# Quantum-circuit token embedding, self-attention and a top-two expert feed-forward layer

A Trainium2 kernel in raw Bass, and a series of changes to it. Each change is traced through the code, then its result is given.

The kernel gathers circuit angles per token, evaluates Pauli-string expectation values on the vector and gpsimd engines, and runs one attention layer per batch across all engines with PSUM banks `b0` to `b7`. Each normalised token row is scattered twice by the gpsimd engine into the DRAM buffer `routed`, one region of rows per expert, and pad rows carrying `NO_TOKEN` close each region. The vector engine then builds the table `t_i`, which names for each block of 128 rows its expert, its first row and the first block of that expert. In the expert phase the sync engine loads blocks into the four slots of `xb`, the tensor and scalar engines run the two projections, and the vector engine scales the result into `y`. The gpsimd engine adds each block into `out` by an indirect DMA; explicit semaphores such as `pads_out`, `scattered`, `block_in`, `share_done` and `added` order every step.

## The inputs

The reference program's inputs, by name, type and shape:

~~~text
x: int32 [8, 512]
L0_tok_quantum_params: float32 [8000, 3, 6, 2]
L0_tok_post_w: float32 [192, 6]
L0_tok_post_b: float32 [192]
L0_attn_W_qkv: float32 [192, 576]
L0_attn_b_qkv: float32 [576]
L0_ffn_Wg: float32 [192, 8]
L0_ffn_W1: float32 [8, 192, 384]
L0_ffn_b1: float32 [8, 384]
L0_ffn_W2: float32 [8, 384, 192]
L0_ffn_b2: float32 [8, 192]
~~~

## The kernel

This version passes the check below. Parts that the changes do not touch are left out, as marked.

~~~python
import itertools
import math
from contextlib import ExitStack
import numpy as np
import concourse.bass as bass
from concourse import mybir
ALU = mybir.AluOpType
ACT = mybir.ActivationFunctionType
AX = mybir.AxisListType
F32 = mybir.dt.float32
I32 = mybir.dt.int32
U32 = mybir.dt.uint32
BF16 = mybir.dt.bfloat16
QUBITS = 6
LAYERS = 3
ANGLES = LAYERS * QUBITS * 2
EPS = 1e-5
ROUNDER = 1.5 * 2.0 ** 23
TWO_PI_HIGH = 6.28125
TWO_PI_LOW = 2 * math.pi - TWO_PI_HIGH
PI_BELOW = 3.1415925
REDUCED = 10
TABLES_READY = 24
X_DONE = 52
CHAIN = 43
Z_SUPPORT = [list(range(1, QUBITS))] + [list(range(q + 1)) for q in range(1, QUBITS)]
X_SUPPORT = [[q, q + 1] for q in range(QUBITS - 1)] + [[QUBITS - 1, 0, 1]]
PAULI_CODE = {"I": 0, "Z": 1, "X": 2, "Y": 3}
# ... lines 29 to 42 left out
def table_place(choice):
    names, sign = pauli_string(choice)
    low = sum(PAULI_CODE[names[k]] * 4 ** k for k in range(3))
    high = sum(PAULI_CODE[names[3 + k]] * 4 ** k for k in range(3))
    return low + (0 if sign > 0 else 64), high
# ... lines 48 to 83 left out
Z_STRINGS = at
PAIRS = QUBITS - 1
X_STRINGS = 9 * PAIRS + 27
def gather_products(eng, out, tables, n, shape, names, support, base, strides, log):
    def place(index):
        return table_place([(j, names[i]) for j, i in zip(support, index)])
# ... lines 90 to 99 left out
def build(nc, token_ids, angles, emb_w, qkv_w, gate_w, up_w, down_w, down_b, out):
    P = 128
    TOKENS = token_ids.shape[0] * token_ids.shape[1]
    BATCHES, SEQ = token_ids.shape
    D = qkv_w.shape[1] // 3
    D0, D1 = P, D - P
    K1 = D1 + 1
    TILES = SEQ // P
    T = TOKENS // P
    E = gate_w.shape[1]
    HID = up_w.shape[1] // E
    HC = HID // P
    SCALE = 1.0 / math.sqrt(D)
    REGION = TOKENS + P
    PAD_ROW = E * REGION
    WIDTH = D + 5
    NO_TOKEN = 1.0e6
    UNROLL = 4
    ROWS_KEPT = 3
    BLOCKS = -(-(2 * TOKENS // P + E - 1) // UNROLL) * UNROLL
    EV_STRIDE = P // TILES
    routed = nc.dram_tensor("routed", (PAD_ROW + P, WIDTH), F32, kind="Internal").ap()
# ... lines 122 to 125 left out
    with ctx:
        def sb(name, shape, dt=F32):
            return ctx.enter_context(nc.sbuf_tensor(name, shape, dt))
        def bank(name):
            return ctx.enter_context(nc.psum_tensor(name, [P, 512], F32))
        def sem(name):
            return ctx.enter_context(nc.semaphore(name))
# ... lines 133 to 185 left out
        def behind_circuit(pattern, **sizes):
            size = int(np.prod(list(sizes.values())))
            view = z_flat[:, taken[0]:taken[0] + size].rearrange(pattern, **sizes)
            taken[0] += size
            return view
# ... lines 191 to 237 left out
        skip = sb("skip", [P, E])
        ge = sb("ge", [P, E, BLOCKS])
        ge_w = sb("ge_w", [P, E - 1, BLOCKS])
        t_exp = sb("t_exp", [P, BLOCKS])
        t_row = sb("t_row", [P, BLOCKS])
        t_first = sb("t_first", [P, BLOCKS])
        t_i = sb("t_i", [P, 3, BLOCKS], I32)
        xb = sb("xb", [P, UNROLL, WIDTH])
        xbt0 = sb("xbt0", [P, P])
        xbt1 = sb("xbt1", [K1, P])
        hid = sb("hid", [P, 2, HID])
        hid_t = sb("hid_t", [P, HID])
        share = sb("share", [P, UNROLL])
        share_w = sb("share_w", [P, UNROLL, 2])
        dest = sb("dest", [P, UNROLL], I32)
        y_raw = sb("y_raw", [P, 2, D])
        y = sb("y", [P, UNROLL, D])
        b0, b1, b2, b3, b4, b5, b6, b7 = [bank(f"bank{i}") for i in range(8)]
# ... lines 256 to 308 left out
        table_done = sem("table_done")
        pads_out = sem("pads_out")
        block_in = [sem(f"block_in{i}") for i in range(UNROLL)]
        xbt_done = sem("xbt_done")
# ... lines 313 to 316 left out
        ht_copied = sem("ht_copied")
        share_done = sem("share_done")
        y_mm = sem("y_mm")
        y_read = sem("y_read")
        y_done = sem("y_done")
        added = [sem(f"added{i}") for i in range(UNROLL)]
        passed = sem("passed")
        def hold(eng):
            eng.sem_inc(passed, 1)
        block = ctx.enter_context(nc.Block())
        @block.sync
        def _(sp):
            sp.dma_start(ids[:, :, :], ids_view).then_inc(ids_in, 16)
            sp.dma_start(wqkv0[:, :], qkv_w[0:P, :]).then_inc(small_in, 16)
            sp.dma_start(wqkv1[:, :], qkv_w[P:D + 1, :]).then_inc(small_in, 16)
            sp.dma_start(wz[:, :, :], emb_w.rearrange("p (j d) -> p j d", j=TILES)).then_inc(small_in, 16)
            sp.dma_start(wg0[:, :], gate_w[0:P, :]).then_inc(small_in, 16)
            sp.dma_start(wg1[:, :], gate_w[P:D, :]).then_inc(small_in, 16)
            sp.dma_start(up0[:, :], up_w[0:P, :]).then_inc(up_in, 16)
            sp.dma_start(up1[:, :], up_w[P:D + 1, :]).then_inc(up_in, 16)
            sp.wait_ge(const_done, 1)
            sp.dma_start(routed[PAD_ROW:PAD_ROW + P, :], pad_rows[:, :]).then_inc(pads_out, 16)
            sp.wait_ge(ev_done, 1)
            sp.dma_start(down, down_w).then_inc(down_in, 16)
            sp.dma_start(down_bias, down_b.partition_broadcast(P)).then_inc(down_in, 16)
            with sp.Fori(0, BATCHES) as b:
                sp.wait_ge(h2_done, b * TILES + TILES)
                sp.dma_start(out_view[bass.ds(b, 1)].rearrange("o p f -> (o p) f"),
                             hres[:, bass.ds(b * TILES, TILES), :].rearrange("p j d -> p (j d)")).then_inc(h2_out, 16)
            sp.wait_ge(count_copied, 2)
            for e in range(E):
                rows = sp.value_load(count_i[0:1, e:e + 1], min_val=0, max_val=TOKENS)
                sp.dma_start(routed[bass.ds(rows + e * REGION, P), :], pad_rows[:, :]).then_inc(pads_out, 16)
            sp.wait_ge(pads_out, 16 * E + 16)
            sp.wait_ge(scattered, 16 * 2 * T)
            sp.wait_ge(table_done, 1)
            for n in range(UNROLL):
                row = sp.value_load(t_i[0:1, 1, n:n + 1], min_val=0, max_val=PAD_ROW)
                sp.dma_start(xb[:, n, :], routed[bass.ds(row, P), :]).then_inc(block_in[n], 16)
            with sp.Fori(0, BLOCKS // UNROLL - 1) as it:
                for n in range(UNROLL):
                    row = sp.value_load(t_i[0:1, 1, bass.ds((it + 1) * UNROLL + n, 1)], min_val=0, max_val=PAD_ROW)
                    sp.wait_ge(xbt_done, it * UNROLL + n + 1)
                    sp.wait_ge(share_done, (it * UNROLL + n) * 2 + 2)
                    sp.dma_start(xb[:, n, :], routed[bass.ds(row, P), :]).then_inc(block_in[n], 16)
            sp.wait_ge(h2_out, 16 * BATCHES)
            for n in range(UNROLL):
                sp.wait_ge(added[n], 16 * (BLOCKS // UNROLL))
        @block.gpsimd
        def _(pool):
            steps = [0]
            def step(instruction):
                steps[0] += 1
                instruction.then_inc(pool_step, 1)
            def join():
                pool.wait_ge(pool_step, steps[0])
            step(pool.memset(pad_rows[:, :], 0.0))
            join()
            pool.memset(pad_rows[:, WIDTH - 1:WIDTH], NO_TOKEN).then_inc(const_done, 1)
            pool.wait_ge(ids_in, 16)
            for t in range(T):
                b, j = divmod(t, TILES)
                pool.indirect_dma_start(out=theta[:, t, :], out_offset=None, in_=angles,
                                        in_offset=bass.IndirectOffsetOnAxis(ids[:, b, j:j + 1], 0)
                                        ).then_inc(angles_in, 16)
            step(pool.memset(ident[:, :], 0.0))
            step(pool.memset(ones[:, :], 1.0))
            step(pool.memset(minus_half[:, :], -0.5))
            step(pool.memset(ones_b[:, :], 1.0))
            step(pool.memset(so_far[:, :], 0.0))
            step(pool.iota(tok_i[:, :], [[SEQ, BATCHES], [1, TILES]], base=0, channel_multiplier=TILES))
            step(pool.iota(blk_i[:, :], [[1, BLOCKS]], base=0, channel_multiplier=0))
            step(pool.iota(exp_i[:, :], [[1, E]], base=0, channel_multiplier=0))
            join()
            step(pool.affine_select(out=ident[:, :], in_=ident[:, :], compare_op=ALU.not_equal, fill=1.0, base=0,
                                    pattern=[[-1, P]], channel_multiplier=1))
            step(pool.affine_select(out=before_f[:, :], in_=ones[:, :], compare_op=ALU.is_gt, fill=0.0, base=0,
                                    pattern=[[1, P]], channel_multiplier=-1))
# ... lines 395 to 398 left out
            step(pool.tensor_copy(before[:, :], before_f[:, :]))
            step(pool.tensor_scalar(region_f[:, :], exp_f[:, :], float(REGION), None, ALU.mult))
            join()
            pool.tensor_copy(exp_f[:, :], exp_i[:, :]).then_inc(const_done, 1)
            xsteps = [0]
            def xstep(instruction):
                xsteps[0] += 1
                instruction.then_inc(x_step, 1)
            def xjoin():
                pool.wait_ge(x_step, xsteps[0])
# ... lines 409 to 422 left out
            by3 = x_str[:, :, :].rearrange("p (a b) t -> p a b t", b=3)
            xstep(pool.tensor_tensor(x_sum[:, :, :], by3[:, :, 0], by3[:, :, 1], ALU.add))
            xjoin()
            xstep(pool.tensor_tensor(x_sum[:, :, :], x_sum[:, :, :], by3[:, :, 2], ALU.add))
            xjoin()
            xstep(pool.tensor_tensor(x_sum[:, 0:3 * PAIRS], x_sum[:, 0:3 * PAIRS],
# ... lines 429 to 432 left out
            sum_by3 = x_sum[:, :, :].rearrange("p (a b) t -> p a b t", b=3)
            xstep(pool.tensor_tensor(x_sum2[:, :, :], sum_by3[:, :, 0], sum_by3[:, :, 1], ALU.add))
            xjoin()
            xstep(pool.tensor_tensor(x_sum2[:, :, :], x_sum2[:, :, :], sum_by3[:, :, 2], ALU.add))
            xjoin()
            xstep(pool.tensor_copy(x_exp[:, 0:PAIRS], x_sum2[:, 0:PAIRS]))
            xstep(pool.tensor_tensor(x_sum2[:, PAIRS:], x_sum2[:, PAIRS:], rzy[:, PAIRS], ALU.mult))
            xjoin()
            xstep(pool.tensor_tensor(x_exp[:, PAIRS], x_sum2[:, PAIRS], x_sum2[:, PAIRS + 1], ALU.add))
            xjoin()
            xstep(pool.tensor_tensor(x_exp[:, PAIRS], x_exp[:, PAIRS], x_sum2[:, PAIRS + 2], ALU.add))
            assert xsteps[0] == X_DONE, xsteps
            def copy_ev(b):
                if not (isinstance(b, int) and b == 0):
                    pool.wait_ge(evt_done, b)
                pool.tensor_copy(ev_b[:, :], ev[:, bass.ds(b * TILES, TILES), :].rearrange("p j e -> p (j e)")
                                 ).then_inc(ev_copied, 1)
            def rstd1(b):
                pool.wait_ge(var1_done, b + 1)
                pool.tensor_tensor(rs1[:, :], ve1[:, :], minus_half[:, :], ALU.pow).then_inc(rs1_done, 1)
            def rstd2(b, s):
                pool.wait_ge(var2_done, b * TILES + s + 1)
                pool.tensor_tensor(rs2[:, s % 2:s % 2 + 1], ve2[:, s % 2:s % 2 + 1], minus_half[:, 0:1], ALU.pow
                                   ).then_inc(rs2_done, 1)
            def scatter(b, kept):
                pool.wait_ge(slot_done, b + 1)
                hold(pool)
                for j in range(TILES):
                    for k in range(2):
                        pool.indirect_dma_start(out=routed, out_offset=bass.IndirectOffsetOnAxis(
                            slot[:, kept, k, j:j + 1], 0), in_=x2[:, kept, j, :], in_offset=None).then_inc(scattered, 16)
                pool.wait_ge(scattered, (b + 1) * (16 * 2 * TILES))
                pool.sem_inc(rows_free, 1)
            pool.sem_inc(rows_free, ROWS_KEPT - 1)
            pool.wait_ge(ev_done, 1)
            copy_ev(0)
            rstd1(0)
            def batch(b, kept, first=False, last=False):
                if not last:
                    copy_ev(b + 1)
                rstd2(b, 0)
                if not last:
                    rstd1(b + 1)
                rstd2(b, 1)
                rstd2(b, 2)
                rstd2(b, 3)
                if not first:
                    scatter(b - 1, (kept - 1) % ROWS_KEPT)
            batch(0, 0, first=True)
            with pool.Fori(0, (BATCHES - 2) // ROWS_KEPT) as i:
                for k in range(ROWS_KEPT):
                    batch(ROWS_KEPT * i + k + 1, (k + 1) % ROWS_KEPT)
            batch(BATCHES - 1, (BATCHES - 1) % ROWS_KEPT, last=True)
            scatter(BATCHES - 1, (BATCHES - 1) % ROWS_KEPT)
            pool.wait_ge(h2_out, 16 * BATCHES)
            pool.wait_ge(table_done, 1)
            with pool.Fori(0, BLOCKS // UNROLL) as it:
                for n in range(UNROLL):
                    m = it * UNROLL + n
                    first_of_expert = pool.value_load(t_i[0:1, 2, bass.ds(m, 1)], min_val=0, max_val=BLOCKS)
                    pool.wait_ge(y_done, m + 1)
                    for k in range(UNROLL):
                        pool.wait_ge(added[k], (first_of_expert + (UNROLL - 1 - k)) // UNROLL * 16)
                    hold(pool)
                    pool.indirect_dma_start(out=out_rows, out_offset=bass.IndirectOffsetOnAxis(dest[:, n:n + 1], 0),
                                            in_=y[:, n, :], in_offset=None, bounds_check=TOKENS - 1,
                                            oob_is_err=False, compute_op=ALU.add).then_inc(added[n], 16)
        @block.vector
        def _(dve):
            steps = [0]
            def step(instruction):
                steps[0] += 1
                instruction.then_inc(dve_step, 1)
            def join():
                dve.wait_ge(dve_step, steps[0])
            step(dve.memset(ev[:, :, :], 0.0))
            step(dve.memset(half_pi[:, :], math.pi / 2))
            dve.memset(xt1[D1:K1, :], 1.0)
            dve.memset(xbt1[D1:K1, :], 1.0)
            step(dve.memset(bloch[:, :, 0, :], 1.0))
            join()
            step(dve.memset(ev[:, :, QUBITS:QUBITS + 1], 1.0))
            dve.wait_ge(angles_in, 16 * T)
            step(dve.tensor_scalar(turns[:, :, :], theta[:, :, :], 1 / (2 * math.pi), ROUNDER, ALU.mult, ALU.add))
            join()
            step(dve.tensor_scalar(turned[:, :, :], turns[:, :, :], ROUNDER, TWO_PI_HIGH, ALU.subtract, ALU.mult))
            step(dve.tensor_scalar(folded[:, :, :], turns[:, :, :], ROUNDER, TWO_PI_LOW, ALU.subtract, ALU.mult))
            join()
            step(dve.tensor_tensor(theta[:, :, :], theta[:, :, :], turned[:, :, :], ALU.subtract))
            join()
            step(dve.tensor_tensor(theta[:, :, :], theta[:, :, :], folded[:, :, :], ALU.subtract))
            join()
            step(dve.tensor_scalar(turned[:, :, :], theta[:, :, :], PI_BELOW, -PI_BELOW, ALU.min, ALU.max))
# ... lines 526 to 528 left out
            def sin_of(layer, gate):
                first = (layer * QUBITS * 2) + gate
                return sine[:, first:first + 2 * QUBITS - 1:2, :]
            def cos_of(layer, gate):
                first = (layer * QUBITS * 2) + gate
                return cosine[:, first:first + 2 * QUBITS - 1:2, :]
# ... lines 535 to 538 left out
            step(dve.tensor_copy(ry[:, :, 0, :], cos_of(1, 0)))
            step(dve.tensor_scalar(ry[:, :, 1, :], sin_of(1, 0), -1.0, None, ALU.mult))
            step(dve.tensor_tensor(rzy[:, :, 0, :], cos_of(1, 1), cos_of(1, 0), ALU.mult))
            step(dve.tensor_scalar(rzy[:, :, 1, :], sin_of(1, 1), -1.0, None, ALU.mult))
            step(dve.tensor_tensor(rzy[:, :, 2, :], cos_of(1, 1), sin_of(1, 0), ALU.mult))
            join()
# ... lines 545 to 553 left out
            join()
            step(dve.tensor_scalar(tables[:, 64:128], tables[:, 0:64], -1.0, None, ALU.mult))
            join()
            assert steps[0] == TABLES_READY, steps
            def times_qubit(result, at, q, factors, first, n):
                step(dve.tensor_tensor(result[:, at:at + 2 * n].rearrange("p (a b) t -> p a b t", a=2),
                                       ry[:, q].unsqueeze(2).to_broadcast([P, 2, n, T]),
                                       factors[:, first:first + n].unsqueeze(1).to_broadcast([P, 2, n, T]), ALU.mult))
# ... lines 562 to 581 left out
            for q in range(QUBITS):
                k = 2 ** len(Z_SUPPORT[q])
                step(dve.tensor_reduce(z_exp[:, q], z_str[:, Z_BLOCK[q]:Z_BLOCK[q] + k].rearrange("p k t -> p t k"),
                                       AX.X, ALU.add))
            join()
            step(dve.tensor_tensor(z_exp[:, :, :], z_exp[:, :, :], cos_of(2, 0), ALU.mult))
# ... lines 588 to 597 left out
            dve.wait_ge(sw_done, 2)
            dve.tensor_scalar(score_w0[:, :], b0[:, 0:D + 1], SCALE, None, ALU.mult)
            dve.tensor_scalar(score_w1[:, :], b1[0:K1, 0:D + 1], SCALE, None, ALU.mult).then_inc(wt_copied, 1)
            base = steps[0]
            class Chain:
                def __init__(self, per):
                    self.per, self.start, self.n = per, 0, 0
                def begin(self, b):
                    self.start, self.n = b * self.per + base, 0
                def step(self, instruction):
                    self.n += 1
                    instruction.then_inc(dve_step, 1)
                def join(self):
                    dve.wait_ge(dve_step, self.start + self.n)
                def join_held(self):
                    self.join()
                    hold(dve)
                def end(self):
                    assert self.n == self.per, self.n
            chain = Chain(CHAIN)
            def emb_copy(b, half):
                dve.wait_ge(emb_done, 2 * b + half + 1)
                dve.tensor_copy(hres[:, bass.ds(b * TILES + 2 * half, 2), :],
                                b0[:, 0:2 * D].rearrange("p (j d) -> p j d", j=2)).then_inc(emb_copied, 1)
            def stats1(b):
                dve.wait_ge(emb_copied, 2 * b + 2)
                hold(dve)
                for j in range(TILES):
                    chain.step(dve.bn_stats(bn1[:, j, :], hres[:, bass.ds(b * TILES + j, 1), :].rearrange("p o d -> p (o d)")))
                chain.join_held()
                for j in range(TILES):
                    chain.step(dve.bn_aggr(mv1[:, j, :], bn1[:, j, :]))
                chain.join()
                dve.tensor_scalar(ve1[:, :], mv1[:, :, 1], EPS, None, ALU.add).then_inc(var1_done, 1)
            def norm1(b):
                dve.wait_ge(rs1_done, b + 1)
                if not (isinstance(b, int) and b == 0):
                    dve.wait_ge(xt_done, b)
                for j in range(TILES):
                    last = dve.tensor_scalar(x1[:, j, :], hres[:, bass.ds(b * TILES + j, 1), :].rearrange(
                        "p o d -> p (o d)"), mv1[:, j, 0:1], rs1[:, j:j + 1], ALU.subtract, ALU.mult)
                last.then_inc(x1_done, 1)
            def norm2(b, kept, s):
                i = b * TILES + s
                dve.wait_ge(rs2_done, i + 1)
                dve.tensor_scalar(x2[:, kept, s, 0:D], hres[:, bass.ds(i, 1), :].rearrange("p o d -> p (o d)"),
                                  mv2[:, s % 2, 0:1], rs2[:, s % 2:s % 2 + 1], ALU.subtract, ALU.mult
                                  ).then_inc(x2_done, 1)
            def val_copy(b, half):
                dve.wait_ge(val_done, 2 * b + half + 1)
                dve.tensor_copy(val[:, 2 * half:2 * half + 2, :],
                                b0[:, 0:2 * D].rearrange("p (j d) -> p j d", j=2)).then_inc(val_copied, 1)
            def row_max(b, s):
                i = b * TILES + s
                dve.wait_ge(score_done, i + 1)
                if not (isinstance(b, int) and b == 0 and s < 2):
                    dve.wait_ge(exp_done, i - 1)
                dve.tensor_reduce(nmax[:, s % 2:s % 2 + 1], (b4, b5)[s % 2][:, :], AX.X, ALU.max, negate=True
                                  ).then_inc(max_done, 1)
            def pt_copy(b, s):
                dve.wait_ge(pt_done, b * TILES + s + 1)
                dve.tensor_copy(prob_t[:, s % 2, :], b6[:, :]).then_inc(pt_copied, 1)
            def residual(b, s):
# ... lines 661 to 665 left out
                row = hres[:, bass.ds(i, 1), :].rearrange("p o d -> p (o d)")
                dve.scalar_tensor_tensor(row, b7[:, 0:D], rinv[:, c:c + 1], row, ALU.mult, ALU.add).then_inc(h2_done, 1)
                dve.wait_ge(h2_done, i + 1)
                hold(dve)
# ... lines 670 to 672 left out
                chain.join()
                dve.tensor_scalar(ve2[:, c:c + 1], mv2[:, c, 1:2], EPS, None, ALU.add).then_inc(var2_done, 1)
            def logit_copy(b):
                dve.wait_ge(logit_done, b * TILES + TILES)
                dve.tensor_copy(logit[:, :, :].rearrange("p j e -> p (j e)"),
                                b1[:, 256:256 + TILES * E]).then_inc(logit_copied, 1)
# ... lines 679 to 705 left out
            def rank_copy(b):
                dve.wait_ge(rank_done, b + 1)
                dve.tensor_tensor(rank[:, :], b1[:, 288:288 + E], region_f[:, :], ALU.add).then_inc(rank_copied, 1)
            def route_b(b, par):
                dve.wait_ge(gap_exp, b + 1)
# ... lines 711 to 714 left out
                chain.step(dve.tensor_tensor(x2[:, par, :, D + 3], x2[:, par, :, D + 2], gap_e[:, :], ALU.mult))
                chain.step(dve.tensor_tensor(so_far[:, :], so_far[:, :], here[:, :], ALU.add))
                dve.wait_ge(rank_copied, b + 1)
                chain.step(dve.tensor_tensor(place[:, :, :], ahead[:, :, :],
                                             rank[:, :].unsqueeze(1).to_broadcast([P, TILES, E]), ALU.add))
                chain.join()
                chain.step(dve.tensor_tensor(slot_e[:, :, :, :], mask[:, :, :, :],
                                             place[:, :, :].unsqueeze(1).to_broadcast([P, 2, TILES, E]), ALU.mult))
                chain.join()
                chain.step(dve.tensor_reduce(slot_f[:, :, :], slot_e[:, :, :, :], AX.X, ALU.add))
                chain.join()
                dve.tensor_copy(slot[:, par, :, :], slot_f[:, :, :]).then_inc(slot_done, 1)
# ... lines 727 to 736 left out
            val_copy(0, 1)
            def batch(b, kept, first=False, last=False):
                before_kept = (kept - 1) % ROWS_KEPT
                chain.begin(b)
                if not first:
                    dve.wait_ge(rows_free, b)
                for s in range(TILES):
# ... lines 744 to 747 left out
                    elif not first:
                        norm2(b - 1, before_kept, TILES - 1)
                    if s == 1 and not last:
                        emb_copy(b + 1, 1)
                    pt_copy(b, s)
                    if s == 1 and not first:
                        logit_copy(b - 1)
                    if s == 0 and not last:
                        emb_copy(b + 1, 0)
                    if s == 1 and not last:
                        stats1(b + 1)
                    if s == 2 and not first:
                        rank_copy(b - 1)
                    if s == 2 and not last:
                        norm1(b + 1)
                    residual(b, s)
                    if s == 1 and not first:
                        route_a(b - 1, before_kept)
                    if s == 3 and not first:
                        route_b(b - 1, before_kept)
                if not last:
# ... lines 769 to 786 left out
            dve.wait_ge(count_copied, 2)
            chain.step(dve.tensor_scalar(count[:, :], count[:, :], float(P - 1), None, ALU.add))
            chain.join()
            chain.step(dve.tensor_copy(nblk_i[:, :], count[:, :]))
            chain.join()
            chain.step(dve.tensor_scalar(nblk_i[:, :], nblk_i[:, :], 7, None, ALU.arith_shift_right))
            chain.join()
            chain.step(dve.tensor_copy(nblk[:, :], nblk_i[:, :]))
            chain.join()
            chain.step(dve.tensor_copy(cum[:, 0, :], nblk[:, :]))
            chain.step(dve.tensor_scalar(skip[:, :], nblk[:, :], -float(P), float(REGION), ALU.mult, ALU.add))
            chain.join()
            c = 0
            for shift in (1, 2, 4):
                chain.step(dve.tensor_copy(cum[:, 1 - c, 0:shift], cum[:, c, 0:shift]))
                chain.step(dve.tensor_tensor(cum[:, 1 - c, shift:E], cum[:, c, shift:E], cum[:, c, 0:E - shift], ALU.add))
                chain.join()
                c = 1 - c
            chain.step(dve.tensor_tensor(ge[:, :, :], blk[:, :].unsqueeze(1).to_broadcast([P, E, BLOCKS]),
                                         cum[:, c, :].unsqueeze(2).to_broadcast([P, E, BLOCKS]), ALU.is_ge))
            chain.join()
            past = ge[:, 0:E - 1, :]
            chain.step(dve.tensor_reduce(t_exp[:, :], past.rearrange("p e m -> p m e"), AX.X, ALU.add))
            for values, result in ((skip, t_row), (nblk, t_first)):
                chain.step(dve.tensor_tensor(ge_w[:, :, :], past, values[:, 0:E - 1].unsqueeze(2).to_broadcast(
                    [P, E - 1, BLOCKS]), ALU.mult))
                chain.join()
                chain.step(dve.tensor_reduce(result[:, :], ge_w[:, :, :].rearrange("p e m -> p m e"), AX.X, ALU.add))
                chain.join()
            chain.step(dve.scalar_tensor_tensor(t_row[:, :], blk[:, :], float(P), t_row[:, :], ALU.mult, ALU.add))
            chain.join()
            chain.step(dve.tensor_scalar(t_row[:, :], t_row[:, :], -float(PAD_ROW), None, ALU.add))
            chain.join()
            chain.step(dve.tensor_tensor(ge_w[:, 0, :], t_row[:, :], ge[:, E - 1, :], ALU.mult))
            chain.join()
            chain.step(dve.tensor_tensor(t_row[:, :], t_row[:, :], ge_w[:, 0, :], ALU.subtract))
            chain.join()
            chain.step(dve.tensor_scalar(t_row[:, :], t_row[:, :], float(PAD_ROW), None, ALU.add))
            chain.join()
            dve.tensor_copy(t_i[:, 0, :], t_exp[:, :])
            dve.tensor_copy(t_i[:, 2, :], t_first[:, :])
            dve.tensor_copy(t_i[:, 1, :], t_row[:, :]).then_inc(table_done, 1)
            def share_of(m, n, round_of):
                dve.wait_ge(block_in[n], round_of * 16)
                dve.scalar_tensor_tensor(share_w[:, n, :], xb[:, n, D:D + 2], t_exp[:, bass.ds(m, 1)],
                                         xb[:, n, D + 2:D + 4], ALU.is_equal, ALU.mult,
                                         accum_out=share[:, n:n + 1]).then_inc(share_done, 1)
                dve.tensor_copy(dest[:, n:n + 1], xb[:, n, D + 4:D + 5]).then_inc(share_done, 1)
            def ht_copy(m):
                dve.wait_ge(ht_done, m + 1)
                dve.tensor_copy(hid_t[:, :], b3[:, 0:HID]).then_inc(ht_copied, 1)
            def finish(m, n, e):
                dve.wait_ge(y_mm, m + 1)
                dve.tensor_tensor(y_raw[:, n % 2, :], (b5, b6)[n % 2][:, 0:D],
                                  down_bias[:, bass.ds(e * D, D)], ALU.add).then_inc(y_read, 1)
                dve.wait_ge(y_read, m + 1)
                dve.wait_ge(share_done, m * 2 + 2)
                dve.tensor_scalar(y[:, n, :], y_raw[:, n % 2, :], share[:, n:n + 1], None, ALU.mult
                                  ).then_inc(y_done, 1)
            dve.wait_ge(down_in, 32)
            dve.wait_ge(table_done, 1)
            share_of(0, 0, 1)
            def expert_block(m, n, it, more, first):
                e = dve.value_load(t_i[0:1, 0, bass.ds(m, 1)], min_val=0, max_val=E - 1)
                ht_copy(m)
                if more:
                    if not (first and n < UNROLL - 1):
                        dve.wait_ge(added[(n + 1) % UNROLL], (it + (n + 1) // UNROLL) * 16)
                    share_of(m + 1, (n + 1) % UNROLL, it + 1 + (n + 1) // UNROLL)
                finish(m, n, e)
            rounds = BLOCKS // UNROLL
            for n in range(UNROLL):
                expert_block(n, n, 0, True, True)
            with dve.Fori(1, rounds - 1) as it:
                for n in range(UNROLL):
                    expert_block(it * UNROLL + n, n, it, True, False)
            for n in range(UNROLL):
                expert_block((rounds - 1) * UNROLL + n, n, rounds - 1, n < UNROLL - 1, False)
        @block.scalar
        def _(act):
            act.wait_ge(dve_step, REDUCED)
            act.activation(sine[:, :, :], turned[:, :, :].rearrange("p t f -> p f t"), ACT.Sin).then_inc(trig_done, 1)
            act.wait_ge(dve_step, REDUCED + 1)
            act.activation(cosine[:, :, :], folded[:, :, :].rearrange("p t f -> p f t"), ACT.Sin,
                           bias=half_pi[:, 0:1], scale=-1.0).then_inc(trig_done, 1)
            def evt_copy(b):
                act.wait_ge(evt_done, b + 1)
                act.copy(ev_t[:, :], b2[:, 0:P]).then_inc(evt_copied, 1)
            def xt_copy(b):
                act.wait_ge(xt_done, b + 1)
                act.copy(xt0[:, :], b2[:, :])
                act.copy(xt1[0:D1, :], b3[0:D1, :]).then_inc(xt_copied, 1)
            def tq_copy(b):
                act.wait_ge(tq_done, b + 1)
                act.copy(tq0[:, :], b2[:, :])
                act.copy(tq1[:, :], b3[0:K1, :]).then_inc(tq_copied, 1)
            def softmax(b, s):
                i = b * TILES + s
                act.wait_ge(max_done, i + 1)
                if not (isinstance(b, int) and b == 0 and s < 2):
                    act.wait_ge(h2_done, i - 1)
                act.activation(prob[:, s % 2, :], (b4, b5)[s % 2][:, :], ACT.Exp, bias=nmax[:, s % 2:s % 2 + 1],
                               accum_out=rsum[:, s % 2:s % 2 + 1]).then_inc(exp_done, 1)
            def x2t_copy(b, s):
                act.wait_ge(x2t_done, b * TILES + s + 1)
                act.copy(x2t0[:, :], b1[:, 0:P])
                act.copy(x2t1[:, :], b1[0:D1, P:2 * P]).then_inc(x2t_copied, 1)
            def gap_exponent(b):
                act.wait_ge(gap_done, b + 1)
                act.activation(gap_e[:, :], gap[:, :], ACT.Exp).then_inc(gap_exp, 1)
            evt_copy(0)
            xt_copy(0)
            tq_copy(0)
            def batch(b, first=False, last=False):
                softmax(b, 0)
                if not last:
# ... lines 903 to 924 left out
            def xbt_copy(m):
                act.wait_ge(xbt_done, m + 1)
                act.copy(xbt0[:, :], b0[:, 0:P])
                act.copy(xbt1[0:D1, :], b0[0:D1, P:2 * P]).then_inc(xbt_copied, 1)
            def gelu(m, n):
                act.wait_ge(up_done, m + 1)
                act.activation(hid[:, n % 2, :], (b1, b2)[n % 2][:, 0:HID], ACT.Gelu).then_inc(gelu_done, 1)
            xbt_copy(0)
            with act.Fori(0, BLOCKS // UNROLL - 1) as it:
                for n in range(UNROLL):
                    gelu(it * UNROLL + n, n)
                    xbt_copy(it * UNROLL + n + 1)
            for n in range(UNROLL):
                gelu(BLOCKS - UNROLL + n, n)
                if n < UNROLL - 1:
                    xbt_copy(BLOCKS - UNROLL + n + 1)
        @block.tensor
        def _(pe):
# ... lines 943 to 951 left out
            for dst, cols in ((b0, slice(0, P)), (b1, slice(P, D + 1))):
                m = cols.stop - cols.start
                pe.matmul(dst[0:m, 0:D + 1], wqk_t0[:, 0, cols], wqk_t0[:, 1, :], start=True, stop=False)
                pe.matmul(dst[0:m, 0:D + 1], wqk_t1[:, 0, cols], wqk_t1[:, 1, :], start=False, stop=True
                          ).then_inc(sw_done, 1)
            pe.wait_ge(wt_copied, 5)
            def ev_transpose(b):
                pe.wait_ge(ev_copied, b + 1)
                if not (isinstance(b, int) and b == 0):
                    pe.wait_ge(tq_copied, b)
                pe.transpose(b2[:, 0:P], ev_b[:, :], ident[:, :]).then_inc(evt_done, 1)
            def embed(b, half):
                if half == 0:
                    pe.wait_ge(evt_copied, b + 1)
                    if not (isinstance(b, int) and b == 0):
                        pe.wait_ge(val_copied, 2 * b)
                else:
                    pe.wait_ge(emb_copied, 2 * b + 1)
                for j in range(2):
                    mm = pe.matmul(b0[:, j * D:(j + 1) * D], ev_t[:, :], wz[:, 2 * half + j, :], start=True, stop=True)
                mm.then_inc(emb_done, 1)
            def x_transposes(b):
                pe.wait_ge(x1_done, b + 1)
                for j in range(TILES):
                    pe.transpose(b2[:, j * P:(j + 1) * P], x1[:, j, 0:P], ident[:, :])
                    mm = pe.transpose(b3[0:D1, j * P:(j + 1) * P], x1[:, j, P:D], ident[:, :])
                mm.then_inc(xt_done, 1)
            def score_factor(b):
                pe.wait_ge(xt_copied, b + 1)
                for dst, cols in ((b2, slice(0, P)), (b3, slice(P, D + 1))):
                    m = cols.stop - cols.start
                    pe.matmul(dst[0:m, :], score_w0[:, cols], xt0[:, :], start=True, stop=False)
                    mm = pe.matmul(dst[0:m, :], score_w1[:, cols], xt1[:, :], start=False, stop=True)
                mm.then_inc(tq_done, 1)
# ... lines 986 to 995 left out
            def scores(b, s):
                i = b * TILES + s
                if s == 0:
                    pe.wait_ge(tq_copied, b + 1)
                if not (isinstance(b, int) and b == 0 and s < 2):
                    pe.wait_ge(exp_done, i - 1)
                t = slice(s * P, (s + 1) * P)
                dst = (b4, b5)[s % 2]
                pe.matmul(dst[:, :], tq0[:, t], xt0[:, :], start=True, stop=False)
                pe.matmul(dst[:, :], tq1[:, t], xt1[:, :], start=False, stop=True).then_inc(score_done, 1)
            def p_transposes(b, s):
                i = b * TILES + s
                pe.wait_ge(exp_done, i + 1)
                if not (isinstance(b, int) and b == 0 and s == 0):
                    pe.wait_ge(pt_copied, i)
                for k in range(TILES):
                    mm = pe.transpose(b6[:, k * P:(k + 1) * P], prob[:, s % 2, k * P:(k + 1) * P], ident[:, :])
                mm.then_inc(pt_done, 1)
# ... lines 1014 to 1024 left out
            def x2_transposes(b, kept, s):
                pe.wait_ge(x2_done, b * TILES + s + 1)
                if s == 0 and not (isinstance(b, int) and b == 0):
                    pe.wait_ge(logit_copied, b)
                if s == 1 and not (isinstance(b, int) and b == 0):
                    pe.wait_ge(rank_copied, b)
                pe.transpose(b1[:, 0:P], x2[:, kept, s, 0:P], ident[:, :])
                pe.transpose(b1[0:D1, P:2 * P], x2[:, kept, s, P:D], ident[:, :]).then_inc(x2t_done, 1)
            def gate(b, s):
                pe.wait_ge(x2t_copied, b * TILES + s + 1)
                dst = b1[:, 256 + s * E:256 + (s + 1) * E]
                pe.matmul(dst, x2t0[:, :], wg0[:, :], start=True, stop=False)
                pe.matmul(dst, x2t1[:, :], wg1[:, :], start=False, stop=True).then_inc(logit_done, 1)
            def ranks(b):
                pe.wait_ge(mask_done, b + 1)
                pe.matmul(b1[:, 288:288 + E], before[:, :], here_b[:, :], start=True, stop=False)
                pe.matmul(b1[:, 288:288 + E], ones_b[:, :], so_far[:, :], start=False, stop=True).then_inc(rank_done, 1)
            ev_transpose(0)
            embed(0, 0)
# ... lines 1044 to 1048 left out
            values(0, 1)
            def batch(b, kept, first=False, last=False):
                scores(b, 1)
                if not last:
# ... lines 1053 to 1098 left out
            def block_transposes(m, n, round_of):
                pe.wait_ge(block_in[n], round_of * 16)
                pe.transpose(b0[:, 0:P], xb[:, n, 0:P], ident[:, :])
                pe.transpose(b0[0:D1, P:2 * P], xb[:, n, P:D], ident[:, :]).then_inc(xbt_done, 1)
            def up_proj(m, n):
                e = pe.value_load(t_i[0:1, 0, bass.ds(m, 1)], min_val=0, max_val=E - 1)
                pe.wait_ge(xbt_copied, m + 1)
                dst = (b1, b2)[n % 2][:, 0:HID]
                pe.matmul(dst, xbt0[:, :], up0[:, bass.ds(e * HID, HID)], start=True, stop=False)
                pe.matmul(dst, xbt1[:, :], up1[:, bass.ds(e * HID, HID)], start=False, stop=True).then_inc(up_done, 1)
            def hid_transposes(m, n):
                pe.wait_ge(gelu_done, m + 1)
                for c in range(HC):
                    mm = pe.transpose(b3[:, c * P:(c + 1) * P], hid[:, n % 2, c * P:(c + 1) * P], ident[:, :])
                mm.then_inc(ht_done, 1)
            def down_proj(m, n, first):
                e = pe.value_load(t_i[0:1, 0, bass.ds(m, 1)], min_val=0, max_val=E - 1)
                pe.wait_ge(ht_copied, m + 1)
                if not (first and n < 2):
                    pe.wait_ge(y_read, m - 1)
                for c in range(HC):
                    mm = pe.matmul((b5, b6)[n % 2][:, 0:D], hid_t[:, c * P:(c + 1) * P],
                                   down[:, bass.ds(e * (HC * D) + c * D, D)], start=(c == 0), stop=(c == HC - 1))
                mm.then_inc(y_mm, 1)
# ... lines 1123 to 1127 left out
            block_transposes(1, 1, 1)
            def expert_block(m, n, it, ahead1, ahead2, first):
                hid_transposes(m, n)
                if ahead1:
                    up_proj(m + 1, n + 1)
                if ahead2:
                    block_transposes(m + 2, (n + 2) % UNROLL, it + 1 + (n + 2) // UNROLL)
                down_proj(m, n, first)
# ... lines 1136 to 1143 left out
def kernel(x, L0_tok_quantum_params, L0_tok_post_w, L0_tok_post_b, L0_attn_W_qkv, L0_attn_b_qkv, L0_ffn_Wg,
# ... lines 1145 to 1170 left out
    for name in arrays:
        arrays[name] = np.ascontiguousarray(arrays[name])
        aps.append(nc.dram_tensor(name, arrays[name].shape, mybir.dt.from_np(arrays[name].dtype),
                                  kind="ExternalInput").ap())
    out = nc.dram_tensor("out", (x.shape[0], x.shape[1], embed), F32, kind="ExternalOutput").ap()
# ... lines 1176 to 1179 left out
~~~

## The check

Each version is built for the chip and then run in the instruction-level simulator with its race detector on. The run must end, and the outputs must be finite and agree with the reference within bounds. A version can fail by a data race (a PSUM bank conflict among them), a semaphore race, a deadlock, NaN or inf, wrong values, a read of memory that it has not written, or a refusal by the build. The simulator fills memory that was never written with NaN and refuses most reads of bytes that still belong to an earlier tile.

## Change 1, to the kernel above

~~~diff
--- before.py
+++ after.py
@@ -347,7 +347,7 @@
             for e in range(E):
                 rows = sp.value_load(count_i[0:1, e:e + 1], min_val=0, max_val=TOKENS)
                 sp.dma_start(routed[bass.ds(rows + e * REGION, P), :], pad_rows[:, :]).then_inc(pads_out, 16)
-            sp.wait_ge(pads_out, 16 * E + 16)
+            sp.wait_ge(pads_out, 16 * E)
             sp.wait_ge(scattered, 16 * 2 * T)
             sp.wait_ge(table_done, 1)
             for n in range(UNROLL):
~~~

The change lowers the `pads_out` count that the sync engine awaits before its first loads of `xb` from `16 * E + 16` to `16 * E`. Two things are to be checked: whether every write of `pad_rows` into `routed` has landed before `xb` is loaded from those rows, and whether the waits on `scattered` and `table_done` order any pad write that the `pads_out` count leaves open.

One DMA writes `routed[PAD_ROW:PAD_ROW + P, :]`, and the loop over `e` issues E more pad writes, each with `.then_inc(pads_out, 16)`. The E + 1 transfers total 16 * E + 16. The sync engine has no earlier wait on `pads_out`, so all of them may be in flight together. The Trainium skill, page "DMA: Bandwidth & Descriptors", states that HWDGE completion is not FIFO per issuing engine. Any E of the transfers can therefore supply 16 * E, with the `PAD_ROW` write among them or left out, and one write stays open.

`scattered` counts the gpsimd row scatters, and `table_done` marks the vector engine's copy into `t_i`. Neither counts a pad write. The first loads into `xb[:, n, :]` take P rows of `routed`, and an expert's last block runs past its own rows into its pad unless its row count is a multiple of P.

No wait that counts the open write stands ahead of such a load. Which transfers met the count is ambiguous, a semaphore race, and a chip can load rows whose pad contents have not landed.

Verdict: it fails with a semaphore race.

Result: the version failed with a semaphore race.

~~~text
SemaphoreRace: SP (I-217) waits for semaphore $154 pads_out >= 128, which can be met by SP (I-61) (incremented it to 16), SP (I-102) (incremented it to 32), SP (I-118) (incremented it to 48), SP (I-134) (incremented it to 64), SP (I-150) (incremented it to 80), SP (I-166) (incremented it to 96), SP (I-182) (incremented it to 112), SP (I-198) (incremented it to 128) and also by SP (I-102) (incremented it to 32), SP (I-118) (incremented it to 48), SP (I-134) (incremented it to 64), SP (I-150) (incremented it to 80), SP (I-166) (incremented it to 96), SP (I-182) (incremented it to 112), SP (I-198) (incremented it to 128), SP (I-214) (incremented it to 144): on hardware the wait may pass after either.
~~~

## Change 2, to the kernel above

~~~diff
--- before.py
+++ after.py
@@ -840,12 +840,12 @@
                 dve.tensor_tensor(y_raw[:, n % 2, :], (b5, b6)[n % 2][:, 0:D],
                                   down_bias[:, bass.ds(e * D, D)], ALU.add).then_inc(y_read, 1)
                 dve.wait_ge(y_read, m + 1)
-                dve.wait_ge(share_done, m * 2 + 2)
-                dve.tensor_scalar(y[:, n, :], y_raw[:, n % 2, :], share[:, n:n + 1], None, ALU.mult
+                dve.tensor_scalar(y[:, n % 2, :], y_raw[:, n % 2, :], share[:, n:n + 1], None, ALU.mult
                                   ).then_inc(y_done, 1)
             dve.wait_ge(down_in, 32)
             dve.wait_ge(table_done, 1)
             share_of(0, 0, 1)
+            share_of(1, 1, 1)
             def expert_block(m, n, it, more, first):
                 e = dve.value_load(t_i[0:1, 0, bass.ds(m, 1)], min_val=0, max_val=E - 1)
                 ht_copy(m)
~~~

The change makes `finish` write `y[:, n % 2, :]`, drops its wait on `share_done`, and adds `share_of(1, 1, 1)` ahead of the expert blocks. Two things are to be checked: whether the slice `y[:, n, :]` that the gpsimd DMA reads is the one `finish` wrote for that block, and whether the write of `share[:, n:n + 1]` has completed before `finish` reads it.

`finish` now fills slices 0 and 1 of `y`, while the gpsimd DMA still takes `in_=y[:, n, :]`. For n = 2 and 3 that slice is not the block's result, which is a fault. The first such DMA follows `pool.wait_ge(y_done, m + 1)` with m = 2, so three calls of `finish` come before it.

Between the write of `share[:, n:n + 1]` and its use stand other vector instructions and the wait on `y_read`. The Trainium skill, page "VectorE: DVE Perf Modes", says one intervening instruction removes the stale read.

`expert_block(0, 0, 0, True, True)` calls `share_of(1, 1, 1)` again, ahead of `finish(0, 0, e)`. Each call adds 2 to `share_done`, so the two opening calls already bring it to 4. The sync engine reloads `xb[:, 1, :]` for block 5 once `xbt_done` is 2, reached with `block_transposes(1, 1, 1)`, and `share_done` is (0 + 1) * 2 + 2 = 4. The repeated call waits only for 16 on `block_in[1]`, met by the first load. Its read of `xb` races with the reload, before any `finish`.

Verdict: it fails with a data race.

Result: the version failed with a data race.

~~~text
RaceCondition: Single-core race (core 0)
READ(xb) without proper synchronization with prior op WRITE(xb) that updates block_in1 to 32, but this READ only waited on block_in1 >= 16. The prior op is SDMA packets on HWDGE queue of SP (qSPDynamicHW) engines 0,1,2,3,4,5,6,7,8,9,10,11,12,13,14,15 (#32 on engine 0).
Prior Instruction I-340 :  SP DMACopy out=[dt.float32@xb_set+197:[[788, 128], [1, 197]], R64[SP_bcreg0_lo:SP_bcreg0_hi]] in=[dt.float32@routed_set:R[SP_tmp_338][[197, 128], [1, 197]], R64[SP_bcreg0_lo:SP_bcreg0_hi]] queue=qSPDynamicHW mode=Copy oob_is_err=True cce_op=AluOpType.bypass single_packet=False ant_dge_precooked=True  update:S[block_in1]+=16
[cut]
~~~

## Change 3, to the kernel above

~~~diff
--- before.py
+++ after.py
@@ -361,7 +361,7 @@
                     sp.dma_start(xb[:, n, :], routed[bass.ds(row, P), :]).then_inc(block_in[n], 16)
             sp.wait_ge(h2_out, 16 * BATCHES)
             for n in range(UNROLL):
-                sp.wait_ge(added[n], 16 * (BLOCKS // UNROLL))
+                sp.wait_ge(added[n], 16 * (BLOCKS // UNROLL) + 16)
         @block.gpsimd
         def _(pool):
             steps = [0]
@@ -463,6 +463,13 @@
                             slot[:, kept, k, j:j + 1], 0), in_=x2[:, kept, j, :], in_offset=None).then_inc(scattered, 16)
                 pool.wait_ge(scattered, (b + 1) * (16 * 2 * TILES))
                 pool.sem_inc(rows_free, 1)
+            step(pool.memset(dest[:, :], TOKENS))
+            step(pool.memset(y[:, :, :], 0.0))
+            join()
+            for n in range(UNROLL):
+                pool.indirect_dma_start(out=out_rows, out_offset=bass.IndirectOffsetOnAxis(dest[:, n:n + 1], 0),
+                                        in_=y[:, n, :], in_offset=None, bounds_check=TOKENS - 1,
+                                        oob_is_err=False, compute_op=ALU.add).then_inc(added[n], 16)
             pool.sem_inc(rows_free, ROWS_KEPT - 1)
             pool.wait_ge(ev_done, 1)
             copy_ev(0)
@@ -492,7 +499,7 @@
                     first_of_expert = pool.value_load(t_i[0:1, 2, bass.ds(m, 1)], min_val=0, max_val=BLOCKS)
                     pool.wait_ge(y_done, m + 1)
                     for k in range(UNROLL):
-                        pool.wait_ge(added[k], (first_of_expert + (UNROLL - 1 - k)) // UNROLL * 16)
+                        pool.wait_ge(added[k], (first_of_expert + (UNROLL - 1 - k)) // UNROLL * 16 + 16)
                     hold(pool)
                     pool.indirect_dma_start(out=out_rows, out_offset=bass.IndirectOffsetOnAxis(dest[:, n:n + 1], 0),
                                             in_=y[:, n, :], in_offset=None, bounds_check=TOKENS - 1,
@@ -850,8 +857,7 @@
                 e = dve.value_load(t_i[0:1, 0, bass.ds(m, 1)], min_val=0, max_val=E - 1)
                 ht_copy(m)
                 if more:
-                    if not (first and n < UNROLL - 1):
-                        dve.wait_ge(added[(n + 1) % UNROLL], (it + (n + 1) // UNROLL) * 16)
+                    dve.wait_ge(added[(n + 1) % UNROLL], (it + (n + 1) // UNROLL) * 16 + 16)
                     share_of(m + 1, (n + 1) % UNROLL, it + 1 + (n + 1) // UNROLL)
                 finish(m, n, e)
             rounds = BLOCKS // UNROLL
~~~

The change fills `dest` and `y`, issues one opening indirect add per `added` semaphore with every index at `TOKENS`, and raises the later `added` thresholds by 16. Two things are to be checked: whether the opening adds leave `out` unchanged and free of conflict with its stores, and whether the first writes to `dest[:, 0:1]` and `y[:, 0, :]` follow the opening add's reads of them.

The memsets fill `dest` with `TOKENS` and `y` with 0.0, and `join()` precedes the four adds. `bounds_check=TOKENS - 1` with `oob_is_err=False` skips larger indices, as it does for pad rows carrying `NO_TOKEN`. Every opening row is dropped, so no byte of `out` is touched while `hres` is stored there.

`share_of(0, 0, 1)` begins by waiting for 16 on `block_in[0]`. That load stands behind `sp.wait_ge(scattered, 16 * 2 * T)`, and every scatter follows the opening adds on the gpsimd queue. The Trainium skill, page "DMA: Bandwidth & Descriptors", states that all 16 engines post a SWDGE increment, and that a completed descriptor implies earlier ones on its queue have finished reading. The opening reads of `dest[:, 0:1]` and `y[:, 0, :]` thus precede both writes.

Slots 1 to 3 wait for 16 on their own `added`; slot 0's reuse waits for 32. At an expert's first block f, the gpsimd threshold on `added[k]` counts (f + 3 - k) // 4 block adds plus the opening one, exactly those issued.

Verdict: it passes the check.

Result: the version passed the check.
